# A change to a kernel

A Trainium2 kernel in raw Bass. Each change is traced through the code before it is run; then its result is given, and at the end why.

## The inputs

From the reference program:

~~~python
kernel_name = 'mk_hybrid_d2_jaxref_r8_2926e0'
~~~

The reference program's inputs, by name, type and shape:

~~~text
L0_attn_a_x: float32 [1, 2048, 128]
L0_attn_a_w_qkv: float32 [384, 128]
L0_attn_a_w_out: float32 [128, 128]
L0_attn_a_q_norm_w: float32 [8]
L0_attn_a_k_norm_w: float32 [8]
L0_attn_b_W_qk: float32 [128, 256]
L0_attn_b_b_qk: float32 [256]
L0_attn_b_W_v: float32 [128, 256]
L0_attn_b_b_v: float32 [256]
L0_attn_b_W_g: float32 [128, 256]
L0_attn_b_b_g: float32 [256]
L0_attn_b_W_o: float32 [256, 128]
L0_attn_b_b_o: float32 [128]
L0_ffn_Win: float32 [128, 64]
L0_ffn_bin_: float32 [64]
L0_ffn_W1: float32 [64, 16]
L0_ffn_b1: float32 [64, 16]
L0_ffn_W2: float32 [64, 16]
L0_ffn_b2: float32 [64]
L0_ffn_Wout: float32 [64, 128]
L0_ffn_bout: float32 [128]
L1_attn_a_W_qkv: float32 [384, 128]
L1_attn_a_W_out: float32 [128, 128]
L1_attn_b_time_decay: float32 [128]
L1_attn_b_time_first: float32 [128]
L1_attn_b_time_mix_k: float32 [1, 1, 128]
L1_attn_b_time_mix_v: float32 [1, 1, 128]
L1_attn_b_time_mix_r: float32 [1, 1, 128]
L1_attn_b_Wk: float32 [128, 128]
L1_attn_b_Wv: float32 [128, 128]
L1_attn_b_Wr: float32 [128, 128]
L1_attn_b_Wo: float32 [128, 128]
L1_ffn_ln1_w: float32 [128]
L1_ffn_ln1_b: float32 [128]
L1_ffn_ln2_w: float32 [128]
L1_ffn_ln2_b: float32 [128]
L1_ffn_conv_w: float32 [128, 1, 3]
L1_ffn_attn_w: float32 [128, 384]
L1_ffn_proj_w: float32 [128, 128]
L1_ffn_router_w: float32 [128, 4]
L1_ffn_expert_wv: float32 [4, 128, 1024]
L1_ffn_expert_proj: float32 [4, 512, 128]
~~~

## The kernel

This version passes the check below. Parts that the changes do not touch are left out, as marked.

~~~python
import numpy as np
import concourse.bass as bass
from concourse import mybir
from contextlib import ExitStack
F32 = mybir.dt.float32
BF16 = mybir.dt.bfloat16
ACT = mybir.ActivationFunctionType
ALU = mybir.AluOpType
AX = mybir.AxisListType
T, C, H = 2048, 128, 16
P = 128
NT = T // P
D = C // H
# ... lines 14 to 17 left out
PARTS = 3
KROWS = PARTS * PARTS * D
# ... lines 20 to 25 left out
        self.sem, self.sent = sem, 0
    def at(self, n):
        return n + self.sent if self.sent else n
    def done(self, n):
        self.sent += n
class Kernel:
    def __init__(self, nc, ctx):
        self.nc, self.ctx, self.counters, self.count = nc, ctx, {}, 0
    def counter(self, name):
        if name not in self.counters:
            self.counters[name] = Counter(self.ctx.enter_context(self.nc.semaphore(name)))
        return self.counters[name]
    def sb(self, name, shape, dtype=F32, ctx=None):
        self.count += 1
        return (ctx or self.ctx).enter_context(self.nc.sbuf_tensor(f"{name}_{self.count}", shape, dtype))
    def ps(self, name, shape, ctx, dtype=F32):
# ... lines 42 to 45 left out
        self.eng, self.counter, self.n = eng, counter, 0
# ... lines 47 to 55 left out
def load_stage(k, d, w):
    nc = k.nc
    with ExitStack() as ctx:
# ... lines 59 to 72 left out
        with nc.Block() as block:
            @block.sync
            def _(sp):
                with nc.allow_non_contiguous_dma(reason="per-channel vectors"):
                    for dst, src in plain:
                        sp.dma_start(dst, src).then_inc(loaded.sem, 16)
                sp.wait_ge(loaded.sem, loaded.at(16 * len(plain)))
# ... lines 80 to 98 left out
def rest_loads(d, w):
# ... lines 100 to 138 left out
    for half in range(2):
        at = slice(half * M0, half * M0 + M0)
# ... lines 141 to 329 left out
def qkv_stage(k, w, jobs, qkv, parts_dram, mode, loads=()):
# ... lines 331 to 338 left out
    with ExitStack() as ctx:
        parts = k.sb("parts", [P, 2, 2, PARTS, QC, C], BF16, ctx)
        rest = k.sb("parts_rest", [P, 2, 2, QC, C], F32, ctx)
        turned_sb = k.sb("parts_t", [P, 2, PARTS, T], BF16, ctx)
        work = k.sb("rope_work", [P, 2, QC, C], F32, ctx)
        out = [k.ps(f"project{n}", [P, BANK], ctx) for n in range(BANKS)]
        tp = [k.ps(f"parts_turn{a}", [P, 2, BANK], ctx, BF16) for a in range(PARTS)]
        loaded = k.counter("loaded")
        projected, evacuated = k.counter("qkv_projected"), k.counter("qkv_evacuated")
        ready = [k.counter(f"qk_ready_{n}") for n in "qk"]
        rounded = [k.counter(f"part_rounded{a}") for a in range(2)]
        left = [k.counter(f"part_left_{n}") for n in "qk"]
        turned = [k.counter(f"part_turned{a}") for a in range(PARTS)]
        copied = [k.counter(f"part_copied{a}") for a in range(PARTS)]
        stored, step_v, step_p = k.counter("parts_stored"), k.counter("qk_step_dve"), k.counter("qk_step_pool")
        tables = {n: (w["cos"], w["sin"]) for n in "qk"}
        if norm:
            tables = {n: (k.sb(f"cos_{n}", [P, NT, D], F32, ctx), k.sb(f"sin_{n}", [P, NT, D], F32, ctx)) for n in "qk"}
# ... lines 357 to 361 left out
        def tiles(c):
            return slice(QC * c, QC * c + QC)
# ... lines 364 to 367 left out
        def rotate(eng, chain, s, c, tmp):
            cos, sin = (t[:, tiles(c), :] for t in tables["qk"[s]])
# ... lines 370 to 391 left out
        with nc.Block() as block:
            @block.tensor
            def _(pe):
# ... lines 395 to 404 left out
                def turn(c):
                    for a in range(PARTS):
# ... lines 407 to 467 left out
            def _(dve):
                chain = Chain(dve, step_v)
                if norm:
                    for n in "qk":
# ... lines 472 to 475 left out
                for n in range(NQ + 2):
# ... lines 477 to 496 left out
                    if n >= 2:
                        for a in range(PARTS):
# ... lines 499 to 519 left out
            def _(sp):
                with nc.allow_non_contiguous_dma(reason="per-channel vectors"):
                    for dst, src in loads:
                        sp.dma_start(dst, src).then_inc(loaded.sem, 16)
                for c in range(NQ):
                    for a in range(PARTS):
                        sp.wait_ge(copied[a].sem, copied[a].at(c + 1))
                    cols = slice(c * BANK, (c + 1) * BANK)
                    for s in range(2):
                        sp.dma_start(parts_dram[s][:, :, cols], turned_sb[:, s, :, cols]).then_inc(stored.sem, 16)
                sp.wait_ge(stored.sem, stored.at(16 * 2 * NQ))
                if loads:
                    sp.wait_ge(loaded.sem, loaded.at(16 * len(loads)))
# ... lines 533 to 539 left out
        for a in range(PARTS):
# ... lines 541 to 556 left out
    first = [min(t for t, (v, _) in enumerate(steps) if v == u) for u in range(len(UNITS))]
# ... lines 558 to 569 left out
    ring, at = [], 0
# ... lines 571 to 589 left out
def attention_stage(k, w, v, parts_dram, scale, y):
# ... lines 591 to 594 left out
    ROWS = KROWS + SHIFT
    counts = []
    with ExitStack() as ctx:
# ... lines 598 to 620 left out
        NL = PARTS * (HG + 1) * 16
# ... lines 622 to 630 left out
        def load_k(eng, g, cols, sig):
            for a in range(PARTS):
                at = slice(a * PARTS * D, (a + 1) * PARTS * D)
                eng.dma_start(uk[at, g % GBUFS, :, cols], k_rows[g][:, :, cols]).then_inc(sig.sem, 16)
        def load_q(eng, g, heads, cols, sig):
            for h in heads:
                for a in range(PARTS):
                    at = slice(a * PARTS * D, (a + 1) * PARTS * D)
                    eng.dma_start(uq[at, g % GBUFS, h, cols], bcast(q_rows[g * HG + h, a][:, cols], 1, PARTS)).then_inc(sig.sem, 16)
        FIRST_COLS, OTHER_COLS, ALL_COLS = slice(0, BANK), slice(BANK, T), slice(0, T)
        with nc.Block() as block:
            @block.sync
            def _(sp):
                def load_group(g):
                    if g >= GBUFS:
                        sp.wait_ge(scored.sem, scored.at(2 * LAST[(g - GBUFS + 1) * NQ - 1] + 2))
                    load_k(sp, g, ALL_COLS, loaded[g % GBUFS])
                    load_q(sp, g, range(HG), ALL_COLS, loaded[g % GBUFS])
                def load_shift(u):
                    at = [n for n, item in enumerate(RING) if item[2] == "shift" and item[3] == u][0]
                    g, j = UNITS[u]
                    sp.wait_ge(stat_used.sem, stat_used.at(at + 1))
                    for h in range(HG):
                        rows = uq[KROWS:ROWS, g % GBUFS, h, j * BANK:(j + 1) * BANK].rearrange("n (i q) -> n i q", q=P)
                        sp.dma_start(rows, mxt[h * SHIFT * QC:(h + 1) * SHIFT * QC, u % 2, :]).then_inc(shift_in[u % 2].sem, 16)
                load_k(sp, 0, FIRST_COLS, begun)
                load_q(sp, 0, range(HG // 2), FIRST_COLS, begun)
                sp.wait_ge(minus_ready.sem, minus_ready.at(1))
                ones = uk[KROWS:ROWS].rearrange("r b h t -> r (b h t)").rearrange("r (c t) -> r c t", t=BANK)
                sp.dma_start(ones, bcast(minus[:], 1, GBUFS * HG * NQ)).then_inc(minus_loaded.sem, 16)
                load_k(sp, 0, OTHER_COLS, loaded[0])
                load_q(sp, 0, range(HG // 2), OTHER_COLS, loaded[0])
# ... lines 663 to 703 left out
            def _(pe):
                def max_unit(n, u, h, s, c):
# ... lines 706 to 710 left out
                    last = nc.tensor.matmul(out[:, 0:width], uq[0:KROWS, b, h, at:at + P], uk[0:KROWS, b, h, c * BANK:c * BANK + width],
# ... lines 712 to 861 left out
def spline_ffn_stage(k, w, xn_t, x):
    nc = k.nc
    HALF = T // 2
    with ExitStack() as ctx:
# ... lines 866 to 872 left out
        with nc.Block() as block:
            @block.tensor
            def _(pe):
# ... lines 876 to 882 left out
                for q in range(NQ):
                    half = q // 2
                    at = slice(half * M0, half * M0 + M0)
# ... lines 886 to 928 left out
def chunk_stage(k, w, kk, v, q_t, k_t, width, keep, out, inner=True):
# ... lines 930 to 934 left out
    with ExitStack() as ctx:
# ... lines 936 to 954 left out
        with nc.Block() as block:
# ... lines 956 to 977 left out
            def _(pe):
                def scores(i, slot, first=False):
# ... lines 980 to 983 left out
                    if inner:
# ... lines 985 to 987 left out
                        for b in range(NB):
                            rows = slice(b * QC * D, (b + 1) * QC * D)
# ... lines 990 to 1030 left out
            def _(dve):
# ... lines 1032 to 1039 left out
                def body(i, slot, first_two=False, early=False, last=False, ahead=True):
                    par = slot % 2
                    if inner:
                        for b in range(NB):
# ... lines 1044 to 1046 left out
                            nc.vector.tensor_tensor(sm[:, par, b, :].rearrange("p (j t) -> p j t", t=P), st_ps[b][:].rearrange("p (j t) -> p j t", t=P),
# ... lines 1048 to 1063 left out
            def _(act):
# ... lines 1065 to 1074 left out
                def take_out(i, par):
                    act.wait_ge(o_ready.sem, o_ready.at(i + 1))
                    nc.scalar.copy(out[:, bass.ds(i, 1), :], o_ps[par][:, 0:VW]).then_inc(o_used.sem, 1)
# ... lines 1078 to 1109 left out
            pv_copied.done(NT)
            s_full.done(NB * NT)
            masked.done(NB * NT)
        o_ready.done(NT)
        o_used.done(NT)
        u_ready.done(NT)
        u_kept.done(NT)
def linear_features_stage(k, w, qkv, v9):
    nc = k.nc
    with ExitStack() as ctx:
        low = k.sb("elu_exp", [P, NT, 2 * C], F32, ctx)
        clipped, exped, step, v_step = k.counter("elu_clipped"), k.counter("elu_exp"), k.counter("elu_step"), k.counter("v9_step")
        v_act = k.counter("v9_act")
        SHARE = 10
        counts = []
        with nc.Block() as block:
            @block.vector
            def _(dve):
                chain = Chain(dve, step)
                for n in range(2):
                    nc.vector.tensor_scalar(low[:, :, n * C:(n + 1) * C], qkv[:, :, n * C:(n + 1) * C], 0.0, None, ALU.min).then_inc(clipped.sem, 1)
                for n in range(2):
                    dve.wait_ge(exped.sem, exped.at(n + 1))
                    part = qkv[:, :, n * C:(n + 1) * C]
                    chain(nc.vector.scalar_tensor_tensor(part, part, 0.0, low[:, :, n * C:(n + 1) * C], ALU.max, ALU.add))
                chain(nc.vector.tensor_scalar(qkv[:, :, 0:C], qkv[:, :, 0:C], float(D) ** -0.5, None, ALU.mult))
                counts.append(chain.n)
            @block.scalar
            def _(act):
                for n in range(2):
                    act.wait_ge(clipped.sem, clipped.at(n + 1))
                    part = low[:, :, n * C:(n + 1) * C]
                    nc.scalar.activation(part, part, ACT.Exp).then_inc(exped.sem, 1)
                act.wait_ge(v_step.sem, v_step.at(1))
                for i in range(SHARE, NT):
                    ins = nc.scalar.copy(v9[:, i, :].rearrange("p (h e) -> p h e", e=D + 1)[:, :, 0:D],
                                         qkv[:, i, 2 * C:3 * C].rearrange("p (h d) -> p h d", d=D))
                ins.then_inc(v_act.sem, 1)
            @block.gpsimd
            def _(pool):
                nc.gpsimd.memset(v9[:], 1.0).then_inc(v_step.sem, 1)
                pool.wait_ge(v_step.sem, v_step.at(1))
                for i in range(SHARE):
                    ins = nc.gpsimd.tensor_copy(v9[:, i, :].rearrange("p (h e) -> p h e", e=D + 1)[:, :, 0:D],
                                                qkv[:, i, 2 * C:3 * C].rearrange("p (h d) -> p h d", d=D))
                ins.then_inc(v_step.sem, 1)
        clipped.done(2)
        exped.done(2)
        step.done(counts[0])
        v_step.done(2)
        v_act.done(1)
def linear_divide_stage(k, num, y):
    nc = k.nc
    with ExitStack() as ctx:
        den = k.sb("linear_den", [P, NT, H], F32, ctx)
        step = k.counter("linear_divide")
        counts = []
        with nc.Block() as block:
            @block.vector
            def _(dve):
                chain = Chain(dve, step)
                n = num[:].rearrange("p t (h e) -> p t h e", e=D + 1)
                chain(nc.vector.tensor_scalar(den[:], n[:, :, :, D], 1e-6, None, ALU.max))
                chain(nc.vector.reciprocal(den[:], den[:]))
                chain(nc.vector.tensor_tensor(y.rearrange("p t (h d) -> p t h d", d=D), n[:, :, :, 0:D], bcast(den[:], 3, D), ALU.mult))
                counts.append(chain.n)
        step.done(counts[0])
def retention_heads_stage(k, w, v, parts_dram, part, diag, ret):
    nc = k.nc
    LONG = 2 * BANK
    ACTU = [(i, 0, min(i * P, LONG)) for i in range(5, NT)]
    DVEU = []
    for i in range(1, NT):
        at = 0 if i < 5 else LONG
        while at < i * P:
            DVEU.append((i, at, min(BANK, i * P - at)))
            at += BANK
    ND = NT // QC
    NA, NV = len(ACTU), ND + len(DVEU)
    DRING = 3
# ... lines 1190 to 1196 stand in the diff
        twice = k.sb("twice_sum", [P, OW], F32, ctx)
        ot = k.sb("own_out_turned", [P, BANK], F32, ctx)
        a_ps = [k.ps(f"abs_act_ps{n}", [P, LONG], ctx) for n in range(2)]
        d_ps = [k.ps(f"abs_dve_ps{n}", [P, BANK], ctx) for n in range(DRING)]
        o_ps = k.ps("own_out_ps", [P, BANK], ctx)
        loaded = [k.counter(f"ret_rows_loaded{n}") for n in range(2)]
        a_full, a_used, d_full, d_used = (k.counter("abs_" + n) for n in ("act_full", "act_used", "dve_full", "dve_used"))
# ... lines 1204 to 1209 stand in the diff
        for n in range(NV):
            order += [("a", m) for m in range(n * NA // NV, (n + 1) * NA // NV)]
            order.append(("d", n))
        PV_AT, TURN_AT, READ_AT = 8, 14, 16
        COPY_AT = (PV_AT + NQ) * NA // NV
        with nc.Block() as block:
            @block.sync
            def _(sp):
                def body(h, par, first=False):
                    if not first:
# ... lines 1220 to 1225 stand in the diff
                body(0, 0, first=True)
                body(1, 1, first=True)
                with sp.Fori(1, H // 2) as n:
                    for par in range(2):
# ... lines 1230 to 1235 stand in the diff
                pool.wait_ge(cleared.sem, cleared.at(2))
                nc.gpsimd.memset(twice[:, VD:VD + 1], 2.0).then_inc(cleared.sem, 1)
                pool.wait_ge(cleared.sem, cleared.at(3))
                nc.gpsimd.memset(vh[:], 0.0).then_inc(cleared.sem, 1)
                pool.wait_ge(cleared.sem, cleared.at(4))
                nc.gpsimd.memset(vh[:, :, :, VD:VD + 1], -1.0).then_inc(cleared.sem, 1)
                pool.wait_ge(cleared.sem, cleared.at(5))
                def body(h, par, first=False):
                    if not first:
                        pool.wait_ge(o_ready.sem, o_ready.at(h - 1))
                    pool.wait_ge(d_used.sem, d_used.at(h * NV + ND))
                    nc.gpsimd.tensor_copy(vh[:, par, :, 0:VD], v[:, :, bass.ds(h * VD, VD)]).then_inc(v_ready.sem, 1)
                    nc.gpsimd.tensor_scalar(sa[:, par, :], sm[:, par, :], 0.0, None, ALU.max).then_inc(abs_ready.sem, 1)
                    pool.wait_ge(abs_ready.sem, abs_ready.at(h + 1))
                body(0, 0, first=True)
                body(1, 1, first=True)
                with pool.Fori(1, H // 2) as n:
                    for par in range(2):
                        body(2 * n + par, par)
            @block.tensor
            def _(pe):
                def own_out(h, par, piece, first=False):
                    if piece == 0:
                        pe.wait_ge(v_ready.sem, v_ready.at(h + 1))
                        pe.wait_ge(abs_ready.sem, abs_ready.at(h + 1))
                        if not first:
                            pe.wait_ge(o_used.sem, o_used.at(2 * h))
                    for i in range(piece * QC, piece * QC + QC):
                        j, g, at = i // QC, i % QC, slice(i * P, (i + 1) * P)
                        o = o_ps[g * OW:(g + 1) * OW, j * P:(j + 1) * P]
                        nc.tensor.matmul(o, vh[:, par, i, :], sm[:, par, at], start=True, stop=False, tile_position=(0, g * OW))
                        ins = nc.tensor.matmul(o, twice[:], sa[:, par, at], start=False, stop=True, tile_position=(0, g * OW))
                    if piece == NQ - 1:
                        ins.then_inc(o_ready.sem, 1)
                def turn_out(h):
                    pe.wait_ge(o_copied.sem, o_copied.at(h + 1))
                    for j in range(NQ):
                        ins = nc.tensor.transpose(o_ps[:, j * P:(j + 1) * P], ot[:, j * P:(j + 1) * P], w["ident"][:])
                    ins.then_inc(o_turned.sem, 1)
                def body(h, turn, par, first=False, second=False):
                    pe.wait_ge(loaded[par].sem, loaded[par].at(turn * NL + NL))
                    for kind, n in order:
                        if kind == "a":
                            slot = (par * NA + n) % 2
                            if not first or n >= 2:
                                pe.wait_ge(a_used.sem, a_used.at(h * NA + (n - 1)))
                            i, at, width = ACTU[n]
                            for b in range(0, width, BANK):
                                ins = nc.tensor.matmul(a_ps[slot][:, b:min(b + BANK, width)], qm[:, par, i * P:(i + 1) * P],
                                                       km[:, par, at + b:at + min(b + BANK, width)], start=True, stop=True)
                            ins.then_inc(a_full.sem, 1)
                            continue
                        if not first or n >= DRING:
                            pe.wait_ge(d_used.sem, d_used.at(h * NV + (n + 1 - DRING)))
                        out = d_ps[n % DRING]
                        if n < ND:
                            for s in range(QC):
                                i = n * QC + s
                                ins = nc.tensor.matmul(out[:, s * P:(s + 1) * P], km[:, par, i * P:(i + 1) * P],
                                                       qm[:, par, i * P:(i + 1) * P], start=True, stop=True)
                        else:
                            i, at, width = DVEU[n - ND]
                            ins = nc.tensor.matmul(out[:, 0:width], qm[:, par, i * P:(i + 1) * P], km[:, par, at:at + width], start=True, stop=True)
                        ins.then_inc(d_full.sem, 1)
                        if PV_AT <= n < PV_AT + NQ and not first:
# ... lines 1301 to 1306 stand in the diff
                    for par in range(2):
                        body(2 * n + par, n, par)
                for piece in range(NQ):
                    own_out(H - 1, 1, piece)
                turn_out(H - 1)
            @block.scalar
            def _(act):
                act.wait_ge(cleared.sem, cleared.at(1))
                def copy_out(h):
                    act.wait_ge(o_ready.sem, o_ready.at(h + 1))
                    if not isinstance(h, int) or h > 0:
                        act.wait_ge(o_turned.sem, o_turned.at(h))
                    nc.scalar.copy(ot[:], o_ps[:]).then_inc(o_copied.sem, 1)
                def body(h, par, first=False):
                    for n, (i, at, width) in enumerate(ACTU):
                        if n == COPY_AT and not first:
                            copy_out(h - 1)
                        act.wait_ge(a_full.sem, a_full.at(h * NA + (n + 1)))
                        ps = a_ps[(par * NA + n) % 2][:, 0:width]
                        nc.scalar.activation(ps, ps, ACT.Abs, accum_out=part[:, bass.ds(h, 1), i, 0:1]).then_inc(a_used.sem, 1)
                body(0, 0, first=True)
                body(1, 1)
                with act.Fori(1, H // 2) as m:
                    for par in range(2):
                        body(2 * m + par, par)
# ... lines 1332 to 1337 stand in the diff
                    o = o_ps[:].rearrange("p (t e) -> p t e", e=OW)
                    r = ret[:, :, bass.ds(h * VD, VD)]
                    nc.vector.tensor_tensor(r, o[:, :, 0:VD], r, ALU.add).then_inc(o_used.sem, 1)
                    nc.vector.tensor_copy(diag[:, bass.ds(h, 1), :], o[:, :, VD]).then_inc(o_used.sem, 1)
                def body(h, par, first=False, first_two=False):
                    for n in range(NV):
                        dve.wait_ge(d_full.sem, d_full.at(h * NV + (n + 1)))
                        if n < ND:
                            if n == 0 and not first_two:
                                dve.wait_ge(o_ready.sem, o_ready.at(h - 1))
                            nc.vector.tensor_tensor(sm[:, par, n * BANK:(n + 1) * BANK].rearrange("p (s t) -> p s t", t=P),
                                                    d_ps[n % DRING][:].rearrange("p (s t) -> p s t", t=P), bcast(w["keep_kq"][:], 1, QC),
                                                    ALU.mult).then_inc(d_used.sem, 1)
                        else:
                            i, at, width = DVEU[n - ND]
                            slot = 1 + (at // BANK) % 2
                            nc.vector.tensor_reduce(part[:, bass.ds(h, 1), i, slot:slot + 1], d_ps[n % DRING][:, 0:width], AX.X, ALU.add,
                                                    apply_absolute_value=True).then_inc(d_used.sem, 1)
                        if n == READ_AT and not first:
                            take_out(h - 1)
                body(0, 0, first=True, first_two=True)
                body(1, 1, first_two=True)
                with dve.Fori(1, H // 2) as n:
                    for par in range(2):
                        body(2 * n + par, par)
                take_out(H - 1)
# ... lines 1364 to 1369 stand in the diff
        d_used.done(NV * H)
        v_ready.done(H)
        abs_ready.done(H)
        o_ready.done(H)
        o_copied.done(H)
        o_turned.done(H)
        o_used.done(2 * H)
def retention_norm_stage(k, w, part, diag, ret, gate, x):
    nc = k.nc
    eps = float(np.finfo(np.float32).eps)
    with ExitStack() as ctx:
        den = k.sb("ret_den", [P, NT, H], F32, ctx)
        sq = k.sb("ret_sq", [P, NT, H * VD], F32, ctx)
        ms = k.sb("ret_ms", [P, NT, H], F32, ctx)
        step, squared, ms_ready, std_ready, gated, biased = (k.counter("ret_" + n) for n in ("step", "squared", "ms", "std", "gated", "biased"))
        counts = []
        with nc.Block() as block:
            @block.scalar
            def _(act):
                nc.scalar.activation(sq[:], ret[:], ACT.Square).then_inc(squared.sem, 1)
                act.wait_ge(ms_ready.sem, ms_ready.at(1))
                nc.scalar.sqrt(ms[:], ms[:]).then_inc(std_ready.sem, 1)
            @block.gpsimd
            def _(pool):
                nc.gpsimd.tensor_tensor(gate[:], gate[:], ret[:], ALU.mult).then_inc(gated.sem, 1)
                nc.gpsimd.tensor_tensor(x[:], x[:], bcast(w["b_o"][:], 1, NT), ALU.add).then_inc(biased.sem, 1)
            @block.vector
            def _(dve):
                chain = Chain(dve, step)
                by_head = den[:].rearrange("p t h -> p h t")
                chain(nc.vector.tensor_reduce(by_head, part[:], AX.X, ALU.add))
                chain(nc.vector.tensor_tensor(by_head, by_head, diag[:], ALU.add))
                chain(nc.vector.tensor_scalar(den[:], den[:], 1.0, 50000.0, ALU.max, ALU.min))
                chain(nc.vector.reciprocal(den[:], den[:]))
                dve.wait_ge(squared.sem, squared.at(1))
                chain(nc.vector.tensor_reduce(ms[:], sq[:].rearrange("p t (h v) -> p t h v", v=VD), AX.X, ALU.add))
                chain(nc.vector.scalar_tensor_tensor(ms[:], ms[:], 1.0 / VD, den[:], ALU.mult, ALU.mult))
                chain(nc.vector.tensor_tensor(ms[:], ms[:], den[:], ALU.mult))
                nc.vector.tensor_scalar(ms[:], ms[:], eps, None, ALU.add).then_inc(ms_ready.sem, 1)
                dve.wait_ge(std_ready.sem, std_ready.at(1))
                chain(nc.vector.reciprocal(ms[:], ms[:]))
                chain(nc.vector.tensor_tensor(ms[:], ms[:], den[:], ALU.mult))
                dve.wait_ge(gated.sem, gated.at(1))
                gv = gate[:].rearrange("p t (h v) -> p t h v", v=VD)
                chain(nc.vector.tensor_tensor(gv, gv, bcast(ms[:], 3, VD), ALU.mult))
                counts.append(chain.n)
        step.done(counts[0])
        for s in (squared, ms_ready, std_ready, gated, biased):
            s.done(1)
def rwkv_stage(k, w, xn_t, out_t):
    nc = k.nc
    with ExitStack() as ctx:
        xm = k.sb("mixed", [P, 3, T], F32, ctx)
        om = k.sb("one_minus_mix", [P, 3], F32, ctx)
        kvr = k.sb("kvr", [P, 3, T], F32, ctx)
        wneg = k.sb("neg_decay", [P, 1], F32, ctx)
        pmax = k.sb("exp_max", [P, T + 1], F32, ctx)
        num = k.sb("wkv_num", [P, T + 1], F32, ctx)
        den = k.sb("wkv_den", [P, T + 1], F32, ctx)
        grow = k.sb("carry_factor", [P, T], F32, ctx)
        add = k.sb("new_factor", [P, T], F32, ctx)
        e1, e2 = xm[:, 0, :], xm[:, 1, :]
        top = xm[:, 2, :]
        wt = k.sb("decay_row", [P, T], F32, ctx)
        ps = k.ps("kvr_ps", [P, 4, BANK], ctx)
        step, mixed, fed, kept, w_ready = (k.counter("rwkv_" + n) for n in ("step", "mixed", "fed", "kept", "w"))
        args, exps = k.counter("rwkv_args"), k.counter("rwkv_exps")
        scaled, max_ready, den_ready, num_ready, add_ready, over = (k.counter("rwkv_" + n) for n in ("scaled", "max", "den", "num", "add", "over"))
        counts = []
        kk, vv, rr = kvr[:, 0, :], kvr[:, 1, :], kvr[:, 2, :]
        with nc.Block() as block:
            @block.vector
            def _(dve):
                chain = Chain(dve, step)
                chain(nc.vector.tensor_scalar(om[:], w["mix"][:], -1.0, 1.0, ALU.mult, ALU.add))
                for n in range(3):
                    dve.wait_ge(scaled.sem, scaled.at(n + 1))
                    nc.vector.scalar_tensor_tensor(xm[:, n, 1:], xn_t[:, 0:T - 1], om[:, n:n + 1], xm[:, n, 1:],
                                                   ALU.mult, ALU.add).then_inc(mixed.sem, 1)
                nc.vector.memset(pmax[:, 0:1], -1e38)
# ... lines 1450 to 1456 left out
                chain(nc.vector.scalar_tensor_tensor(wt[:], kk, w["first"][:, 0:1], pmax[:, 0:T], ALU.add, ALU.max))
                dve.wait_ge(kept.sem, kept.at(2 * NQ))
                nc.vector.tensor_tensor(e1, pmax[:, 0:T], wt[:], ALU.subtract).then_inc(args.sem, 1)
                nc.vector.scalar_tensor_tensor(e2, kk, w["first"][:, 0:1], wt[:], ALU.add, ALU.subtract).then_inc(args.sem, 1)
# ... lines 1461 to 1650 left out
def store_stage(k, x, out):
    nc = k.nc
    stored = k.counter("stored")
    with nc.Block() as block:
        @block.sync
        def _(sp):
            sp.dma_start(out.rearrange("o (t p) c -> p (o t) c", p=P), x[:]).then_inc(stored.sem, 16)
            sp.wait_ge(stored.sem, stored.at(16))
# ... lines 1659 to 1736 left out
def build(nc, d, out):
    ctx = ExitStack()
    with ctx:
# ... lines 1740 to 1754 left out
        parts_dram = [nc.dram_tensor(f"{n}_parts", (C, PARTS, T), BF16, kind="Internal").ap() for n in "qk"]
# ... lines 1756 to 1816 left out
~~~

## The check

Each version is built for the chip and then run in the instruction-level simulator with its race detector on. The run must end, and the outputs must be finite and agree with the reference within bounds. A version can fail by a data race, a semaphore race, a deadlock, NaN or inf, wrong values, a read of memory that it has not written, or a refusal by the build. The simulator fills memory that was never written with NaN and refuses most reads of bytes that still belong to an earlier tile.

## Change 1, to the kernel above

~~~diff
--- before.py
+++ after.py
@@ -1190,7 +1190,7 @@
     assert NV % DRING == 0
     OW = 32
     with ExitStack() as ctx:
-        qm, km = (k.sb(f"head_{n}", [KROWS, 2, T], BF16, ctx) for n in "qk")
+        qm, km = (k.sb(f"head_{n}", [P, 2, T], BF16, ctx) for n in "qk")
         sm = k.sb("own_scores", [P, 2, T], F32, ctx)
         sa = k.sb("own_positive", [P, 2, T], F32, ctx)
         vh = k.sb("ret_v_head", [P, 2, NT, OW], F32, ctx)
@@ -1204,6 +1204,8 @@
         v_ready, abs_ready = k.counter("ret_v_ready"), k.counter("own_abs_ready")
         o_ready, o_used, cleared = k.counter("own_out_ready"), k.counter("own_out_used"), k.counter("abs_cleared")
         o_copied, o_turned = k.counter("own_out_copied"), k.counter("own_out_turned")
+        q_padded, k_padded = k.counter("ret_q_padded"), k.counter("ret_k_padded")
+        PADDED = slice(64, P)
         NL = 2 * PARTS * 16
         q_rows, k_rows = (parts_dram[s].rearrange("(h d) a t -> h a d t", d=D) for s in range(2))
         order = []
@@ -1220,6 +1222,9 @@
                         sp.wait_ge(a_full.sem, a_full.at(h * NA - NA))
                         sp.wait_ge(d_full.sem, d_full.at(h * NV - NV))
                     for a in range(PARTS):
+                        if first and a == PARTS - 1:
+                            sp.wait_ge(q_padded.sem, q_padded.at(par + 1))
+                            sp.wait_ge(k_padded.sem, k_padded.at(par + 1))
                         at = slice(a * PARTS * D, (a + 1) * PARTS * D)
                         sp.dma_start(qm[at, par, :], bcast(q_rows[h, a], 0, PARTS)).then_inc(loaded[par].sem, 16)
                         sp.dma_start(km[at, par, :], k_rows[h]).then_inc(loaded[par].sem, 16)
@@ -1230,6 +1235,9 @@
                         body(2 * n + par, par)
             @block.gpsimd
             def _(pool):
+                for par in range(2):
+                    nc.gpsimd.memset(km[PADDED, par, :], 0.0).then_inc(k_padded.sem, 1)
+                    pool.wait_ge(k_padded.sem, k_padded.at(par + 1))
                 nc.gpsimd.memset(part[:], 0.0).then_inc(cleared.sem, 1)
                 pool.wait_ge(cleared.sem, cleared.at(1))
                 nc.gpsimd.memset(twice[:], 0.0).then_inc(cleared.sem, 1)
@@ -1301,6 +1309,8 @@
                             own_out(h - 1, 1 - par, n - PV_AT, first=second)
                         if n == TURN_AT and not first:
                             turn_out(h - 1)
+                pe.wait_ge(q_padded.sem, q_padded.at(2))
+                pe.wait_ge(k_padded.sem, k_padded.at(2))
                 body(0, 0, 0, first=True)
                 body(1, 0, 1, second=True)
                 with pe.Fori(1, H // 2) as n:
@@ -1332,6 +1342,8 @@
                 copy_out(H - 1)
             @block.vector
             def _(dve):
+                for par in range(2):
+                    nc.vector.memset(qm[PADDED, par, :], 0.0).then_inc(q_padded.sem, 1)
                 dve.wait_ge(cleared.sem, cleared.at(1))
                 def take_out(h):
                     dve.wait_ge(o_turned.sem, o_turned.at(h + 1))
@@ -1364,6 +1376,8 @@
         for par in range(2):
             loaded[par].done(NL * H // 2)
         cleared.done(5)
+        q_padded.done(2)
+        k_padded.done(2)
         a_full.done(NA * H)
         a_used.done(NA * H)
         d_full.done(NV * H)
~~~

### Trace

1. The diff, hunk by hunk.
 - `qm`, `km` go from `[KROWS, 2, T]` to `[P, 2, T]` BF16, that is 72 to 128 partitions.
 - New counters `q_padded`, `k_padded`, and `PADDED = slice(64, P)`, partitions 64 to 127.
 - The sync body gains two waits before the `a == PARTS - 1` loads of the first two heads.
 - The gpsimd block starts with two memsets of `km[PADDED, par, :]`, each followed by a wait.
 - The tensor block waits for both counters at 2 before its first body.
 - The vector block starts with two memsets of `qm[PADDED, par, :]`.
 - `q_padded.done(2)` and `k_padded.done(2)` are added at the end.

2. Shapes and space. `PARTS = 3`, `D = 128 // 16 = 8`, so `KROWS = 72`. Each tile holds 2 * 2048 * 2 = 8192 bytes per partition before and after. A tensor with fewer partitions already reserves its bytes on all 128, so SBUF use does not grow. P is 128, which is the most a tensor may have.

3. Which rows are written by whom? The loads use `at = slice(a * PARTS * D, (a + 1) * PARTS * D)`: rows 0–23 for a = 0, 24–47 for a = 1, 48–71 for a = 2. The memsets write 64–127. Together these cover 0–127, for each par and all 2048 columns. The overlap is rows 64–71, touched only by a = 2. Is that overlap ordered, memset first? If the memset came last, eight real rows would be zeroed.

4. First trip of the sync body, h = 0, par = 0, first = True. Loads for a = 0 and a = 1 go out at once onto rows 0–47, disjoint from the memsets. At a = 2 sync waits `q_padded.at(1)` and `k_padded.at(1)`, then issues rows 48–71. Value 1 of `q_padded` comes from the par 0 memset, the first vector instruction of the block; value 1 of `k_padded` comes from the par 0 gpsimd memset. Second trip, h = 1, par = 1: the waits are for 2, which needs both memsets. The overlap is ordered in both halves, for q and for k separately.

5. Could value 1 of `q_padded` come from the par 1 memset, given no wait between the two vector memsets? Both increments are attached to instructions of one engine, and the Trainium skill's PSUM page says the VectorE queue is strict FIFO and that engine-attached updates fire on completion. The two memsets write disjoint bytes, so nothing between them needs a wait. On gpsimd, where eight cores are not ordered against each other by program order, the loop has `pool.wait_ge(k_padded.sem, k_padded.at(par + 1))` after each memset, so value 1 can only be par 0. No second engine increments either counter.

6. Later trips, h = 2 to 15, `first` False: no pad wait. Sync waits `a_full.at(h * NA - NA)` and `d_full.at(h * NV - NV)`. With NA = 11 and NV = 4 + 14 = 18, at h = 2 that is 11 and 18, all of head 0's matmuls, which are the readers of par 0. At h = 15 it is 154 and 252, covering heads 0 to 13, and head 13 was the last user of par 1. These loads write rows 0–71 only, so rows 72–127 keep their zeros to the end. Nothing else printed writes `qm` or `km`.

7. The tensor reads. All three matmul forms use `qm[:, par, ...]` and `km[:, par, ...]`, now 128 contraction rows. Are rows 72–127 written before the first read? The tensor engine waits `q_padded.at(2)` and `k_padded.at(2)` before `body(0, 0, 0, first=True)`, so both halves are zero in both tensors. Rows 0–71 wait on `loaded[par].at(turn * NL + NL)` with NL = 2 * 3 * 16 = 96; six DMAs of 16 per head per par give exactly 96. For turn 7 that is 768, equal to `NL * H // 2`. So no unwritten byte enters a product, and the extra 56 rows add 0 * 0.

8. Does contraction over 128 change anything in PSUM? The output still has 128 partitions and up to 512 columns per matmul, with start and stop both true. Banks and counters are unchanged. `own_out` reads `vh`, `sm`, `twice`, `sa`, not the padded tiles.

9. Legality. Memsets start at partition 64 and span 64 partitions, in SBUF, BF16, by VectorE and GpSimd; neither touches PSUM. A BF16 start address in each half is a multiple of two bytes (par 1 starts 4096 bytes on). The Trainium skill describes port sharing between those two engines as blocking, which costs time rather than correctness.

10. Deadlock? Sync waits on vector and gpsimd memsets. Those memsets are first on their engines and wait for nothing; gpsimd waits only for its own completions. Vector then waits `cleared.at(1)`, which gpsimd reaches after its two pads. The tensor engine's waits are met by the same memsets. No cycle is formed; the scalar engine's first wait on `cleared` is merely later.

11. Neighbours of the gpsimd insertion. `memset(part[:], 0.0)` follows and its waits up to `cleared.at(5)` are unchanged, with `cleared.done(5)` still right. The new counters take two increments each per run of the stage, matched by `done(2)`, so `at` stays correct on any reuse.

12. Two more semaphores are requested. The total of counters across all stages includes left-out lines and cannot be formed; nothing printed shows it at the limit.

13. Weighing. The riskiest new access is the a = 2 load over rows 64–71, which the memsets also write; `sp.wait_ge(q_padded.sem, q_padded.at(par + 1))` and its `k_padded` twin close it. The next is the 128-row matmul read, closed by the two tensor waits at 2. The forecast is that the version passes, with the semaphore total as the only remaining doubt.

Verdict before the run: it passes the check (chance of passing: 94 in 100).

### Result

The version passed the check. It also gave the right result on a Trainium2 chip.

## Why change 1 passed

A near version failed with a data race:

~~~text
RaceCondition: Serialization hazard (Pool instruction with Q7 core 0 writing SBUF partitions 64-79 then Pool instruction with Q7 core 4 writing SBUF partitions 64-79): the earlier instruction is Pool instruction #194 and engine Pool is only synchronized with Pool instructions through #192 when the current instruction issues; two Q7 cores both reading, or both writing, the same 16 SBUF partitions at the same time can corrupt data and hang the Pool engine (seen on trn2 hardware). Make the Pool engine wait for the earlier instruction's completion before it issues the current one.
Earlier instruction:
[cut]
~~~

From that version to this one:

~~~diff
--- before.py
+++ after.py
@@ -1238,4 +1238,5 @@
                 for par in range(2):
                     nc.gpsimd.memset(km[PADDED, par, :], 0.0).then_inc(k_padded.sem, 1)
+                    pool.wait_ge(k_padded.sem, k_padded.at(par + 1))
                 nc.gpsimd.memset(part[:], 0.0).then_inc(cleared.sem, 1)
                 pool.wait_ge(cleared.sem, cleared.at(1))
~~~

The easiest place to break was the Pool queue's start. `nc.gpsimd.memset(km[PADDED, par, :], 0.0)` starts at partition 64, so Q7 cores count from there and core 0 writes 64–79. The next memset, `nc.gpsimd.memset(part[:], 0.0)`, covers all partitions from 0, so core 4 writes 64–79. Different cores then hit the same 16 partitions, although the tensors differ.

The line that keeps it right is `pool.wait_ge(k_padded.sem, k_padded.at(par + 1))`; its second trip, for value 2, stands directly before the `part` memset. The two `km` memsets share a start, so they alone do not swap cores.

The near version lacks only that line. Its message names core 0 then core 4, both writing 64–79, with Pool instruction #194 not waited for; the pair is likely the second `km` memset and the `part` memset, as the later instruction is cut off. The deciding rule comes from the message. The Trainium skill's GPSIMD page supports the half that consecutive Pool instructions are no barrier between cores.

The padding itself holds because the last-part loads wait for both pad counters, and the tensor engine waits for both at 2 before reading 128 rows.

The trace in hindsight. The forecast was right. Steps 4 and 7 decided it as argued: the order of memset and load on rows 64–71, and the zeros before the first 128-row read. 

The main risk was missed. Step 5 quotes the deciding wait but uses it only to show that value 1 belongs to par 0, and step 11 reaches `memset(part[:], 0.0)` without asking which Q7 cores write partitions 64–79.

Recounted: NA is 11, NV is 4 + 14 = 18, the h = 15 waits are 154 and 252, and the last load wait is 768. The 4, 14 and 18 use `QC` and `BANK`, whose definitions are left out. The result settles step 12's doubt over the semaphore total.

To carry over. When a change adds a Pool compute instruction whose operand starts at another partition than its neighbour's, map the Q7 cores from each start, and check for a completion wait between them wherever different cores write the same 16 partitions.
